# A change to a kernel

A Trainium2 kernel in raw Bass. Each change is traced through the code before it is run; then its result is given, and at the end why.

## The inputs

The reference program's inputs, by name, type and shape:

~~~text
x: float32 [64, 64, 128]
ctx_1024: float32 [64, 64, 128]
g_xattn: float32 [1]
g_ffn: float32 [1]
L0_ffn_shared_w1: float32 [512, 128]
L0_ffn_shared_w2: float32 [128, 512]
L0_ffn_experts_w1: float32 [8, 512, 128]
L0_ffn_experts_w2: float32 [8, 128, 512]
L0_ffn_gate_w: float32 [8, 128]
~~~

## The kernel

This version passes the check below. Parts that the changes do not touch are left out, as marked.

~~~python
import concourse.bass as bass
from concourse import mybir
from contextlib import ExitStack
def flamingo_gated_moe(nc, xP, ctxT, g_both, sw1T, sw2T, w1T, w2T, gateT, outP):
    f32 = mybir.dt.float32
    bf16 = mybir.dt.bfloat16
    i32 = mybir.dt.int32
    u32 = mybir.dt.uint32
    ALU = mybir.AluOpType
    ACT = mybir.ActivationFunctionType
    AX = mybir.AxisListType.X
    ds = bass.ds
    P = 128
    S = 64
    D = 128
    T = xP.shape[1]
    H = sw1T.shape[1]
    E = w1T.shape[1] // H
    STRIP = gateT.shape[1]
    K = 2
    TILES = T // P
    HC = H // P
    G = 4
    GROUPS = TILES // G
    GW = G * D
    GS = G * S
    EPS = 1e-5
# ... lines 28 to 34 left out
    SEGMENTS = KINDS * E
# ... lines 36 to 58 left out
    POWERS2 = 4
    LAST = GROUPS - 1
    LATE = LAST - 1
# ... lines 62 to 79 left out
    LOADS = ((0, 1), (1, 2), (2, 4), (4, 6), (6, 8))
    load_of = [next(i for i, (a, b) in enumerate(LOADS) if a <= g < b) for g in range(GROUPS)]
    stack = ExitStack()
    with stack:
# ... lines 84 to 87 left out
        x_dram = nc.dram_tensor("expert_rows", ((E + 1) * REGION, ROW), f32, kind="Internal").ap()
        y_dram = nc.dram_tensor("y_rows", (K * T + PADS * P, D), f32, kind="Internal").ap()
        y_by_token = [y_dram[k * T:(k + 1) * T, :].rearrange("(p c) d -> p (c d)", p=P) for k in range(K)]
        xres = sb("xres", [P, T])
        kT = sb("kT", [D, T])
        nT = sb("nT", [D, T])
        n = sb("n", [P, TILES, ROW])
        pad = sb("pad", [P, PADS, ROW])
        sw1 = sb("sw1", [D, H])
        sw2 = sb("sw2", [P, HC * D])
        w2 = sb("w2", [P, E * HC * D])
        w1_ring = sb("w1_ring", [D, W_RING, H])
        gT = sb("gT", [D, STRIP])
        strips = sb("strips", [P, P])
        ident = sb("ident", [P, P])
        mask = sb("mask", [P, S])
        ident_b = sb("ident_b", [P, P], bf16)
        ident_s = sb("ident_s", [P, G, S], bf16)
        before = sb("before", [P, P], bf16)
# ... lines 107 to 114 left out
        tanh_g = sb("tanh_g", [P, 2])
        stats = sb("stats", [P, 2, 2, G, 6])
        mv = sb("mv", [P, GROUPS + 3, 2, G, 2])
        var_eps = sb("var_eps", [P, GROUPS + 3, 2, G])
        rstd = sb("rstd", [P, GROUPS + 3, 2, G])
        shift = sb("shift", [P, GROUPS + 3, 2, G])
        neg_mean = sb("neg_mean", [P, GROUPS + 3, 2, G])
        half_bits = sb("half_bits", [P, 2, 2, G], i32)
        square = sb("square", [P, 2, 2, G])
        minus_half = sb("minus_half", [P, G])
# ... lines 125 to 128 left out
        sT = sb("sT", [P, 2, HC, GW])
        pick = sb("pick", [P, GROUPS, G, K, E])
# ... lines 131 to 135 left out
        slot = sb("slot", [P, TILES, K], i32)
        second_at = sb("second_at", [P, (GROUPS - GB) * G])
        offset_at = sb("offset_at", [P, (GROUPS - GB) * G, E])
        offset = sb("offset", [P, (GROUPS - GB) * G])
# ... lines 140 to 147 left out
        rows = sb("rows", [P, SEGMENTS])
# ... lines 149 to 166 left out
        gate = sb("gate", [P, USED])
        dest = sb("dest", [P, USED], i32)
        x_ring = sb("x_ring", [P, X_RING, ROW])
        xT = sb("xT", [D, X_SETS, SET * P])
        hT = sb("hT", [P, H_SLOTS, H])
        y = sb("y", [P, Y_RING, D])
        bank = [stack.enter_context(nc.psum_tensor(f"bank{i}", [P, 512], f32)) for i in range(8)]
        ps_q, ps_n = bank[1], bank[2]
        ps_s = [bank[0], bank[4], bank[7], bank[5], bank[0], bank[7], bank[0], bank[7]]
        COPIED = (4, 5)
        ps_warm = bank[3]
        ps_logit, ps_pos = bank[3][:, 3 * P:3 * P + G * STRIP], bank[3][:, G * E:(1 + PARTS) * G * E]
        ps_strips = bank[2][:, 0:P]
        ps_gc = bank[3][:, (1 + PARTS) * G * E:(1 + PARTS) * G * E + E]
        ps_early = bank[3][:, (1 + PARTS) * G * E + E:(1 + PARTS) * G * E + 2 * E]
        ps_so, ps_sup = [bank[4], bank[7]] * (LATE // 2) + [bank[0]], [bank[5], bank[6]]
        ps_last_sup, ps_last_so = [bank[1], bank[2], bank[5], bank[6]], [bank[1], bank[2]]
        ps_x = bank[0]
        shared = kT
        second_rows = [nT[:, g * GW:(g + 1) * GW] for g in range(LAST)] + [q[:, 0]]
# ... lines 187 to 191 left out
        x_in = [sem(f"x_in{i}") for i in range(len(LOADS))]
        ctx_in = [sem(f"ctx_in{i}") for i in range(len(LOADS))]
        sw_in = sem("sw_in")
        sw2_in = sem("sw2_in")
        w2_in = sem("w2_in")
        tanh_done = sem("tanh_done")
        s_psum = sem("s_psum")
        scores_done = sem("scores_done")
        scores_copied = sem("scores_copied")
        warm_ready = sem("warm_ready")
        stats1_part = sem("stats1_part")
        stats1_done = sem("stats1_done")
        shift1_done = sem("shift1_done")
        q_done = sem("q_done")
        attn_psum = sem("attn_psum")
        x1_done = sem("x1_done")
        stats2_part = sem("stats2_part")
        stats2_done = sem("stats2_done")
        rstd2_done = sem("rstd2_done")
        shift2_done = sem("shift2_done")
        pairs_done = sem("pairs_done")
        n_done = sem("n_done")
        nT_psum = sem("nT_psum")
        nT_done = sem("nT_done")
# ... lines 216 to 233 left out
        sup_psum = sem("sup_psum")
# ... lines 235 to 247 left out
        y_loaded = [[sem(f"y_loaded{k}_{g}") for g in range(GROUPS)] for k in range(K)]
        last_y_loaded = [sem(f"last_y_loaded{half}") for half in range(2)]
# ... lines 250 to 254 left out
        def at_least(eng, semaphore, value):
            if value > 0:
                eng.wait_ge(semaphore, value)
# ... lines 258 to 261 left out
        def ps_up(b):
            return bank[bank_of(b, UP_BANKS)]
        def ps_y(b):
            return bank[bank_of(b, Y_BANKS)][:, 0:D]
        def group(g):
            return slice(g * GW, (g + 1) * GW)
        def tile(g, t):
            return slice(g * GW + t * D, g * GW + (t + 1) * D)
        def half_cols(half):
# ... lines 271 to 278 stand in the diff
            return max((a for a in range(g) if ps_s[a] is ps_s[g]), default=None)
        def first(g):
            return g, 1
        def second(g):
            return g + 2, 0
        block = stack.enter_context(nc.Block())
        @block.sync
        def _(sp):
            def load_tokens(i):
                a, b = LOADS[i]
                sp.dma_start(xres[:, a * GW:b * GW], xP[:, a * GW:b * GW]).then_inc(x_in[i], 16)
# ... lines 290 to 295 left out
            sp.wait_ge(x_in[1], 16)
            load_tokens(2)
            sp.dma_start(sw1[:, :], sw1T).then_inc(sw_in, 16)
# ... lines 299 to 303 left out
            for half in range(2):
                cols = slice(half * E * H // 2, (half + 1) * E * H // 2)
                sp.dma_start(w2[:, cols], w2T[:, cols]).then_inc(w2_in, 16)
# ... lines 307 to 315 left out
            def load_w1(i):
# ... lines 317 to 322 left out
                at_least(sp, up_psum, last_with(first_of(i - W_RING)) + 1 if i >= W_RING else 0)
                sp.dma_start(w1_ring[:, slot_w], w1T[:, ds(at, H)]).then_inc(w1_in[slot_w], 16)
            def load_x(s):
                at_least(sp, xT_psum, s - X_SETS + 1)
                at_least(sp, gap_done, s - X_SETS + 1)
# ... lines 328 to 337 left out
            def store(g):
                sp.wait_ge(out_done, g + 1)
                sp.dma_start(outP[:, group(g)], xres[:, group(g)]).then_inc(stored, 16)
# ... lines 341 to 350 left out
            early_y = [(k, g) for g in range(GB) for k in range(K)] + [(0, g) for g in range(GB, GROUPS)]
# ... lines 352 to 380 left out
            sp.dma_start(second_rows[LAST][:, half_cols(0)], y_by_token[1][:, last_cols(0)]).then_inc(last_y_loaded[0], 16)
            for g in range(GC, LAST):
                load_y(1, g)
            for g in range(GC, LAST):
                store(g)
            sp.wait_ge(last_added, 2)
            sp.dma_start(outP[:, last_cols(1)], xres[:, last_cols(1)]).then_inc(stored, 16)
            sp.wait_ge(stored, 16 * (GROUPS + 1))
        @block.gpsimd
        def _(pool):
            step = [0]
            def chained(instruction):
                step[0] += 1
                instruction.then_inc(pool_steps, 1)
                pool.wait_ge(pool_steps, step[0])
            chained(pool.memset(minus_half[:, :], -0.5))
            chained(pool.memset(ident[:, :], 0.0))
            chained(pool.affine_select(out=ident[:, :], in_=ident[:, :], compare_op=ALU.not_equal, fill=1.0,
# ... lines 399 to 403 left out
            for half in range(P // S):
                chained(pool.affine_select(out=ident_s[:, :, :], in_=ident_s[:, :, :], compare_op=ALU.not_equal, fill=1.0,
                                           base=-half * S, pattern=[[0, G], [-1, S]], channel_multiplier=1))
            chained(pool.memset(mask[:, :], 1.0))
            chained(pool.affine_select(out=mask[:, :], in_=mask[:, :], compare_op=ALU.is_ge, fill=0.0,
                                       base=S, pattern=[[1, S]], channel_multiplier=-1))
# ... lines 410 to 425 stand in the diff
                                           base=0, pattern=[[1, P]], channel_multiplier=-1))
                chained(pool.memset(ones[:, :], 1.0))
                chained(pool.affine_select(out=not_before[:, :], in_=ones[:, :], compare_op=ALU.is_ge, fill=0.0,
                                           base=0, pattern=[[-1, P]], channel_multiplier=1))
                chained(pool.iota(n[:, :, ID], pattern=[[1, TILES]], base=0, channel_multiplier=TILES,
# ... lines 431 to 443 left out
                chained(pool.iota(pad[:, :, ID], pattern=[[P, PADS]], base=K * T, channel_multiplier=1,
                                  allow_small_or_imprecise_dtypes=True))
                pool.memset(unused[:, 0:1], 0.0).then_inc(consts_ready, 1)
            def scatter_x(g, t, k):
                i = g * G + t
# ... lines 449 to 458 stand in the diff
            norm2(1)
            for g in range(GROUPS):
                pool.wait_ge(slots_done, g + 1)
                for i, (t, k) in enumerate([(t, k) for t in range(G) for k in range(K if g < GB else 1)]):
                    scatter_x(g, t, k)
                    if (g, i) == (0, 1):
                        norm2(2)
                    elif (g, i) == (0, 6):
                        norm2(3)
            later = [(g, t) for g in range(GB, GROUPS) for t in range(G)]
# ... lines 469 to 474 left out
            for b in range(USED):
                scatter_y(b)
                if b == 0:
                    pool.wait_ge(slots_done, GROUPS + 1)
# ... lines 479 to 482 left out
        def _(act):
            act.dma_start(kT[:, 0:GW], ctxT[:, 0:GW]).then_inc(ctx_in[0], 16)
            act.dma_start(kT[:, GW:2 * GW], ctxT[:, GW:2 * GW]).then_inc(ctx_in[1], 16)
            act.dma_start(tanh_g[:, :], g_both).then_inc(g_in, 16)
            act.dma_start(gT[:, :], gateT).then_inc(gT_in, 16)
# ... lines 488 to 505 stand in the diff
                    act.activation(n[:, g * G + t, 0:D], xres[:, tile(g, t)], ACT.Identity,
                                   bias=shift[:, slot, kind, t:t + 1], scale=rstd[:, slot, kind, t:t + 1]).then_inc(n_done, 1)
# ... lines 508 to 515 stand in the diff
                at_least(act, logit_psum, g)
                act.activation(strips[:, :], ps_strips, ACT.Copy).then_inc(strips_done, 1)
            def shared_silu(i):
                g = i // HC
                act.wait_ge(sup_psum, i + 1)
                at_least(act, sdown_done, g - 1)
                act.activation(sT[:, g % 2, i % HC], ps_sup[i % 2][:, :], ACT.Silu).then_inc(sT_done, 1)
            def copy_shared(g):
                act.wait_ge(sdown_done, g + 1)
                act.activation(shared[:, group(g)], ps_so[g][:, :], ACT.Copy, scale=tanh_g[:, 1:2]).then_inc(shared_out, 1)
            def tanh_gates():
                act.wait_ge(g_in, 16)
                act.activation(tanh_g[:, :], tanh_g[:, :], ACT.Tanh).then_inc(tanh_done, 1)
                act.wait_ge(tanh_done, 1)
                act.activation(half_g[:, :], tanh_g[:, 1:2], ACT.Copy, scale=0.5).then_inc(tanh_done, 1)
                act.wait_ge(tanh_done, 2)
            centre_and_scale(0, 0)
            centre_and_scale(0, 1)
            tanh_gates()
            centre_and_scale(1, 0)
# ... lines 536 to 542 stand in the diff
            shared_silu(0)
            copy_scores(4)
            centre_and_scale(3, 0)
            copy_scores(5)
            shared_silu(1)
            shared_silu(2)
# ... lines 549 to 552 left out
            evacuate_nT(1)
# ... lines 554 to 562 left out
            evacuate_nT(2)
# ... lines 564 to 572 left out
            evacuate_nT(3)
# ... lines 574 to 584 left out
            evacuate_nT(4)
# ... lines 586 to 594 left out
            evacuate_nT(5)
# ... lines 596 to 601 left out
            evacuate_nT(6)
# ... lines 603 to 608 left out
            evacuate_nT(7)
# ... lines 610 to 616 left out
            def set_gates(s):
                act.wait_ge(gap_done, s + 1)
                cols = slice(sets[s][0], last_of(s))
                act.activation(tanh_gap[:, cols], gap[:, cols], ACT.Tanh, scale=0.5).then_inc(gate_done, 1)
                act.wait_ge(gate_done, 2 * s + 1)
                act.activation(gate[:, cols], tanh_gap[:, cols], ACT.Identity, bias=half_g[:, :], scale=half_g[:, :])\
                    .then_inc(gate_done, 1)
            def silu(b):
                act.wait_ge(up_psum, b + 1)
                at_least(act, y_psum, last_with(b - H_SLOTS) + 1 if b >= H_SLOTS else 0)
                act.activation(hT[:, b % H_SLOTS], ps_up(b)[:, :], ACT.Silu).then_inc(hT_done, 1)
            def evacuate_y(b):
                act.wait_ge(y_psum, b + 1)
                at_least(act, scattered[b % Y_RING], 16 * (b // Y_RING))
                act.wait_ge(gate_done, 2 * (set_of[b] + 1))
                act.activation(y[:, b % Y_RING], ps_y(b), ACT.Copy, scale=gate[:, b:b + 1]).then_inc(y_done, 1)
# ... lines 633 to 640 left out
            act.wait_ge(sdown_done, LAST - 1)
            for c in range(HC):
                act.wait_ge(sup_psum, HC * LAST + c + 1)
                act.activation(sT[:, LAST % 2, c], ps_last_sup[c][:, :], ACT.Silu).then_inc(sT_done, 1)
            for j in range(Y_RING):
                act.wait_ge(scattered[j], 16 * len(range(j, USED, Y_RING)))
            act.dma_start(second_rows[LAST][:, half_cols(1)], y_by_token[1][:, last_cols(1)]).then_inc(last_y_loaded[1], 16)
            act.wait_ge(last_added, 1)
            act.dma_start(outP[:, last_cols(0)], xres[:, last_cols(0)]).then_inc(stored, 16)
        @block.vector
        def _(dve):
            step = [0]
            def chained(instruction):
                step[0] += 1
                instruction.then_inc(route, 1)
                dve.wait_ge(route, step[0])
            def mean_variance(g, slot_kind, which, part_done):
                slot, kind = slot_kind
                for t in range(G):
                    dve.bn_stats(stats[:, which, g % 2, t, :], xres[:, tile(g, t)]).then_inc(part_done, 1)
                dve.wait_ge(part_done, G * (2 * g + 1))
# ... lines 662 to 671 stand in the diff
                if g < GROUPS // 2:
                    for_power(first(g)).then_inc(stats1_done, 1)
            def norms(slots, kinds):
                out, var = rstd[:, slots, kinds], var_eps[:, slots, kinds]
                bits, sq = half_bits[:, :, kinds], square[:, :, kinds]
                chained(dve.tensor_scalar(var, mv[:, slots, kinds, :, 1], EPS, None, ALU.add))
                chained(dve.tensor_scalar(bits, var.bitcast(i32), 1, None, ALU.logical_shift_right))
                chained(dve.tensor_scalar(out.bitcast(i32), bits, -1.0, float(0x5f3759df), ALU.mult, ALU.add))
                for _ in range(3):
                    chained(dve.tensor_tensor(sq, out, out, ALU.mult))
                    chained(dve.scalar_tensor_tensor(out=sq, in0=sq, scalar=-0.5, in1=var, op0=ALU.mult, op1=ALU.mult))
                    chained(dve.scalar_tensor_tensor(out=out, in0=sq, scalar=1.5, in1=out, op0=ALU.add, op1=ALU.mult))
                return dve.scalar_tensor_tensor(out=shift[:, slots, kinds], in0=mv[:, slots, kinds, :, 0], scalar=-1.0,
                                                in1=out, op0=ALU.mult, op1=ALU.mult)
            def mask_scores(g):
                if g == 0:
                    dve.wait_ge(consts_ready, 1)
                if g in COPIED:
                    dve.wait_ge(scores_copied, COPIED.index(g) + 1)
                else:
                    dve.wait_ge(s_psum, g + 1)
                from_ = masked(g) if g in COPIED else ps_s[g][:, 0:GS]
# ... lines 694 to 706 stand in the diff
            def add_shared(g):
                dve.wait_ge(shared_out, g + 1)
                dve.tensor_tensor(xres[:, group(g)], xres[:, group(g)], shared[:, group(g)], ALU.add).then_inc(shared_done, 1)
            def choose(g):
                tiles = slice(g * G, (g + 1) * G)
# ... lines 712 to 726 left out
                if g < GB:
                    chained(dve.tensor_tensor(to_add[:, 0:E, 1:].rearrange("p e t -> p t e"), pick[:, g, :, 0], pick[:, g, :, 1],
                                              ALU.add))
# ... lines 730 to 732 left out
                dve.tensor_tensor_scan(so_far[:, 0:apart].rearrange("p e t -> p (e t)"),
                                       restart[:, 0:apart].rearrange("p e t -> p (e t)"),
                                       to_add[:, 0:apart].rearrange("p e t -> p (e t)"), 0.0, ALU.mult, ALU.add)\
                    .then_inc(so_far_done, 1)
            def place(g):
                tiles = slice(g * G, (g + 1) * G)
# ... lines 739 to 745 left out
                if g < GB:
                    dve.tensor_tensor(placed[:, :, :, :], pick[:, g], at.unsqueeze(2).to_broadcast([P, G, K, E]), ALU.mult)\
                        .then_inc(pos_read, 1)
                else:
                    dve.tensor_tensor(placed[:, :, :, :].rearrange("p t k e -> p t (k e)"),
                                      pick[:, g].rearrange("p t k e -> p t (k e)"), at, ALU.mult).then_inc(pos_read, 1)
                dve.wait_ge(pos_read, g + 1)
                if g < GB:
                    dve.tensor_reduce(slot[:, tiles, :], placed[:, :, :, :], AX, ALU.max).then_inc(slots_done, 1)
                else:
                    dve.tensor_reduce(slot[:, tiles, 0], placed[:, :, 0, :], AX, ALU.max).then_inc(slots_done, 1)
# ... lines 757 to 761 left out
            def place_second():
                chained(dve.tensor_tensor(offset_at[:, :, :], pick[:, GB:, :, 1, :].rearrange("p g t e -> p (g t) e"),
                                          count[:, 0:E].unsqueeze(1).to_broadcast([P, (GROUPS - GB) * G, E]), ALU.mult))
                chained(dve.tensor_reduce(offset[:, :], offset_at[:, :, :], AX, ALU.add))
                dve.tensor_tensor(slot[:, GB * G:, 1], second_at[:, :], offset[:, :], ALU.add).then_inc(slots_done, 1)
            def whole_blocks(segments, shift):
                chained(dve.tensor_scalar(rows_i[:, segments], rows_i[:, segments], shift, shift, ALU.logical_shift_right,
                                          ALU.logical_shift_left))
                chained(dve.tensor_copy(rows[:, segments], rows_i[:, segments]))
            def look_up(lo, hi, segments, moved):
# ... lines 772 to 776 left out
                chained(dve.tensor_tensor(as_table(steps), as_table(passed),
                                          expert_step[:, 0:segments].unsqueeze(1).to_broadcast([P, used, segments]), ALU.mult))
                chained(dve.tensor_reduce(expert_of[:, lo:hi], as_table(steps), AX, ALU.add))
                chained(dve.tensor_tensor(as_table(gained), as_table(passed)[0:1],
                                          gain[0:1, 0:segments].unsqueeze(1).to_broadcast([1, used, segments]), ALU.mult))
                chained(dve.tensor_reduce(row_f[:, lo:hi], as_table(gained), AX, ALU.add))
                if moved is None:
                    chained(dve.tensor_tensor(row_at[:, lo:hi], row_f[:, lo:hi], block_start[0:1, lo:hi], ALU.add))
                else:
                    chained(dve.scalar_tensor_tensor(out=row_at[:, lo:hi], in0=row_f[:, lo:hi], scalar=moved,
                                                     in1=block_start[0:1, lo:hi], op0=ALU.add, op1=ALU.add))
                dve.tensor_scalar(weight_at[:, lo:hi], expert_of[0:1, lo:hi], float(E - 1), float(H), ALU.min, ALU.mult)\
                    .then_inc(tables_done, 1)
            def tables_early():
                dve.wait_ge(consts_ready, 3)
                chained(dve.tensor_copy(rows_i[:, 0:E], count_early[:, :]))
                whole_blocks(slice(0, E), P_SHIFT + 1)
                chained(dve.tensor_scalar(gain[:, 0:E], rows[:, 0:E], -1.0, float(REGION), ALU.mult, ALU.add))
                chained(dve.tensor_tensor_scan(upto[:, 0:E], ones_s[:, 0:E], rows[:, 0:E], 0.0, ALU.mult, ALU.add))
                look_up(0, EARLY, E, None)
            def early_rows():
                chained(dve.tensor_scalar(capped[:, 1:], upto[:, 0:E], float(EARLY * P), None, ALU.min))
                chained(dve.tensor_tensor(taken[:, :], capped[:, 1:], capped[:, 0:E], ALU.subtract))
                chained(dve.tensor_scalar(base[:, :], taken[:, 0:1], -float(EARLY * P), None, ALU.add))
                chained(dve.tensor_tensor(starts[:, 0:E], region_row[:, 0:E], taken[:, :], ALU.add))
            def tables_full():
                chained(dve.tensor_copy(rows_i[:, 0:E], count[:, 0:E]))
                whole_blocks(slice(0, E), P_SHIFT + 1)
                chained(dve.tensor_tensor(length[:, 0:E], rows[:, 0:E], taken[:, :], ALU.subtract))
                chained(dve.tensor_tensor(gain[:, 0:E - 1], starts[:, 1:E], starts[:, 0:E - 1], ALU.subtract))
                chained(dve.tensor_tensor(gain[:, 0:E - 1], gain[:, 0:E - 1], length[:, 0:E - 1], ALU.subtract))
                chained(dve.tensor_tensor_scan(upto[:, 0:E], ones_s[:, 0:E], length[:, 0:E], float(EARLY * P), ALU.mult, ALU.add))
                look_up(EARLY, FULL, E, base[0:1, :])
            def region_ends():
                first, total = slice(0, E), slice(2 * E, 3 * E)
                chained(dve.tensor_copy(until[:, first], count[:, 0:E]))
                chained(dve.tensor_tensor(until[:, E:2 * E], count[:, 0:E], count_gc[:, :], ALU.add))
                chained(dve.tensor_tensor(until[:, total], count[:, 0:E], count[:, E:], ALU.add))
                dve.tensor_tensor(end_row[:, :], until[0:1, total], region_row[0:1, 0:E], ALU.add).then_inc(end_row_done, 1)
            def tables_rest():
                chained(dve.tensor_scalar(rows_i[:, E:], until[:, :], float(P - 1), None, ALU.add))
                whole_blocks(slice(E, SEGMENTS), P_SHIFT)
                chained(dve.tensor_tensor(length[:, E:], rows[:, E:], rows[:, 0:SEGMENTS - E], ALU.subtract))
                chained(dve.tensor_tensor(starts[:, E:SEGMENTS], region_row[:, :], rows[:, 0:SEGMENTS - E], ALU.add))
                chained(dve.tensor_tensor(gain[:, :], starts[:, 1:], starts[:, 0:SEGMENTS], ALU.subtract))
                chained(dve.tensor_tensor(gain[:, :], gain[:, :], length[:, :], ALU.subtract))
                chained(dve.tensor_tensor_scan(upto[:, :], ones_s[:, :], length[:, :], float(EARLY * P), ALU.mult, ALU.add))
# ... lines 824 to 828 left out
            dve.memset(ones_s[:, :], 1.0)
            dve.memset(starts[:, SEGMENTS:], float(E * REGION))
            dve.memset(capped[:, 0:1], 0.0)
            dve.memset(expert_step[:, :], 1.0)
            chained(dve.memset(pad[:, :, :], 0.0))
# ... lines 834 to 846 stand in the diff
            mask_scores(3)
            statistics2(1)
            statistics1(4)
            choose(0)
            residual(2)
            place(0)
            statistics2(2)
            mask_scores(4)
            statistics1(5)
            mask_scores(5)
            norms(slice(4, 6), slice(1, 2)).then_inc(pairs_done, 1)
            mask_scores(6)
            residual(3)
            mask_scores(7)
            statistics2(3)
            statistics1(6)
            residual(4)
            choose(1)
            place(1)
            residual(5)
            statistics2(4)
            statistics2(5)
            statistics1(7)
            norms(slice(6, 8), slice(0, 2)).then_inc(pairs_done, 1)
            choose(2)
            place(2)
            residual(6)
            statistics2(6)
            choose(3)
            residual(7)
            place(3)
            statistics2(7)
            choose(4)
            norms(slice(8, 10), slice(0, 1)).then_inc(pairs_done, 1)
# ... lines 881 to 886 left out
            def copy_xT(s):
                blocks = len(sets[s])
                dve.wait_ge(xT_psum, s + 1)
                at_least(dve, up_psum, last_of(s - X_SETS) if s >= X_SETS else 0)
                dve.tensor_copy(xT[:, s % X_SETS, 0:blocks * P], ps_x[:, 0:blocks * P]).then_inc(xT_done, 1)
            def gate_gaps(s):
                blocks = len(sets[s])
                cols = slice(sets[s][0], last_of(s))
                ring = slice(s % X_SETS * SET, s % X_SETS * SET + blocks)
                chained(dve.tensor_tensor(is_second[:, cols], x_ring[:, ring, AT + 1].bitcast(u32), expert_of[:, cols], ALU.is_equal))
                chained(dve.tensor_tensor(margin[:, cols], x_ring[:, ring, TOP], x_ring[:, ring, TOP + 1], ALU.subtract))
                chained(dve.scalar_tensor_tensor(out=dest[:, cols], in0=is_second[:, cols], scalar=float(T),
                                                 in1=x_ring[:, ring, ID], op0=ALU.mult, op1=ALU.add))
                chained(dve.tensor_scalar(side[:, cols], is_second[:, cols], -2.0, 1.0, ALU.mult, ALU.add))
                dve.tensor_tensor(gap[:, cols], side[:, cols], margin[:, cols], ALU.mult).then_inc(gap_done, 1)
            def add_first(g):
                dve.wait_ge(y_loaded[0][g], 16)
                dve.tensor_tensor(xres[:, group(g)], xres[:, group(g)], kT[:, group(g)], ALU.add).then_inc(half_done, 1)
            def add_second(g):
                dve.wait_ge(half_done, g + 1)
                dve.wait_ge(y_loaded[1][g], 16)
                dve.tensor_tensor(xres[:, group(g)], xres[:, group(g)], second_rows[g], ALU.add).then_inc(out_done, 1)
            choose(LAST)
            copy_xT(0)
            place(LAST)
# ... lines 912 to 931 left out
            def add_last_half(half):
                cols = last_cols(half)
                dve.wait_ge(last_y_loaded[half], 16)
                dve.wait_ge(half_done, GROUPS + half)
                dve.tensor_tensor(xres[:, cols], xres[:, cols], second_rows[LAST][:, half_cols(half)], ALU.add)\
                    .then_inc(half_done, 1)
            def add_last_shared(half):
                cols = last_cols(half)
                dve.wait_ge(half_done, GROUPS + 1 + half)
                dve.wait_ge(sdown_done, GROUPS + half)
                dve.scalar_tensor_tensor(out=xres[:, cols], in0=ps_last_so[half][:, half_cols(half)], scalar=tanh_g[:, 1:2],
                                         in1=xres[:, cols], op0=ALU.mult, op1=ALU.add).then_inc(last_added, 1)
            def add_late():
                dve.wait_ge(half_done, LATE + 1)
                dve.wait_ge(y_loaded[1][LATE], 16)
                dve.tensor_tensor(xres[:, group(LATE)], xres[:, group(LATE)], second_rows[LATE], ALU.add)\
                    .then_inc(late_summed, 1)
            def add_late_shared():
                dve.wait_ge(late_summed, 1)
                dve.wait_ge(sdown_done, LATE + 1)
                dve.scalar_tensor_tensor(out=xres[:, group(LATE)], in0=ps_so[LATE][:, :], scalar=tanh_g[:, 1:2],
                                         in1=xres[:, group(LATE)], op0=ALU.mult, op1=ALU.add).then_inc(out_done, 1)
            for g in range(GB, GROUPS):
# ... lines 955 to 964 left out
        def _(pe):
            def score(g):
                pe.wait_ge(ctx_in[load_of[g]], 16)
# ... lines 968 to 971 left out
                elif scored_in_bank_of(g) is not None:
                    pe.wait_ge(scores_done, scored_in_bank_of(g) + 1)
                pe.matmul(ps_s[g][:, 0:GS], ident_b[:, :], ident_s[:, :, :].rearrange("p t d -> p (t d)"), start=True, stop=False,
                          skip_group_check=True)
                for t in range(G):
                    for half in range(P // S):
                        at = g * GW + t * P + half * S
                        k_s = kT[:, at:at + S]
                        last = pe.matmul(ps_s[g][half * S:(half + 1) * S, t * S:(t + 1) * S], k_s, k_s, start=False,
                                         stop=(t == G - 1), skip_group_check=True)
# ... lines 982 to 988 stand in the diff
                    for half in range(P // S):
# ... lines 990 to 1006 stand in the diff
            def logits(g):
                pe.wait_ge(strips_done, g + 1)
                at_least(pe, pos_read, g)
                pe.transpose(ps_logit, strips[:, :], ident[:, :]).then_inc(logit_psum, 1)
            def positions(g):
# ... lines 1012 to 1019 left out
                last = pe.matmul(out, ones[:, :], share, start=False, stop=True)
                if g == GB - 1:
                    last = pe.matmul(ps_early, ones[:, :], so_far[:, 0:E, G], start=True, stop=True)
                if g == GC - 1:
                    last = pe.matmul(ps_gc, ones[:, :], so_far[:, E:, G], start=True, stop=True)
                last.then_inc(pos_psum, 1)
            def counts():
                pe.wait_ge(pos_read, GROUPS)
# ... lines 1028 to 1041 stand in the diff
                if (g, t) == (0, 0):
                    pe.wait_ge(sw2_in, 16)
                    pe.wait_ge(scores_done, 2)
                if (g, t) == (1, 0):
                    pe.wait_ge(scores_done, 8)
                at_least(pe, shared_out, g - 1)
                for c in range(HC):
                    last = pe.matmul(ps_so[g][:, cols], sT[:, g % 2, c, cols], sw2[:, c * D:(c + 1) * D],
                                     start=(c == 0), stop=(c == HC - 1))
                if t == G - 1:
                    last.then_inc(sdown_done, 1)
            def keep_warm(times):
                for _ in range(times):
                    pe.matmul(ps_warm[:, :], warm[:, 0:P], warm[:, :], start=True, stop=True)
            pe.wait_ge(warm_ready, 1)
            keep_warm(8)
            score(0)
            score(1)
# ... lines 1060 to 1072 stand in the diff
            shared_up(2)
            positions(0)
            score(6)
            shared_up(3)
            score(7)
            shared_down(0, 0)
# ... lines 1079 to 1083 left out
            shared_up(4)
            logits(1)
            shared_up(5)
            shared_down(0, 3)
            transpose_n(2)
            shared_up(6)
            apply_scores(4)
            shared_up(7)
# ... lines 1092 to 1095 left out
            shared_up(8)
            shared_up(9)
            shared_down(1, 1)
            logits(2)
            shared_up(10)
            shared_down(1, 2)
            transpose_n(3)
            shared_up(11)
# ... lines 1104 to 1106 left out
            shared_up(12)
            shared_up(13)
            apply_scores(6)
            positions(2)
            shared_up(14)
# ... lines 1112 to 1117 left out
            shared_up(15)
            logit_strips(4)
            positions(3)
            shared_up(16)
            shared_down(3, 0)
            shared_up(17)
            logits(4)
            shared_up(18)
# ... lines 1126 to 1128 left out
            shared_up(19)
# ... lines 1130 to 1132 left out
            shared_up(20)
            shared_up(21)
# ... lines 1135 to 1138 left out
            shared_up(22)
            shared_up(23)
# ... lines 1141 to 1143 left out
            shared_up(24)
            logits(6)
            shared_down(4, 3)
            shared_up(25)
# ... lines 1148 to 1150 left out
            def transpose_rows(s):
                if s == 0:
                    pe.wait_ge(scores_done, GROUPS)
                at_least(pe, xT_done, s)
                for i, b in enumerate(sets[s]):
# ... lines 1156 to 1158 left out
                    last = pe.transpose(ps_x[:, i * P:(i + 1) * P], x_ring[:, j, 0:D], ident[:, :])
                last.then_inc(xT_psum, 1)
            weight_reg = [pe.alloc_register(f"pe_weight{i}") for i in range(4)]
            def set_weights(b):
                pe.reg_load(weight_reg[b % 4], weight_at[0:1, b:b + 1])
            def up(b):
                s = set_of[b]
                w = weights_of(b)
                pe.wait_ge(xT_done, s + 1)
                pe.wait_ge(w1_in[w % W_RING], 16 * (w // W_RING + 1))
# ... lines 1169 to 1177 stand in the diff
                width = 2 * P if b < FULL else P
                for j in range(H // width):
                    c = (b % 2) * (HC // 2) + j if b < FULL else j
                    last = pe.matmul(ps_up(b)[:, j * width:(j + 1) * width],
                                     w1_ring[:, w % W_RING, c * P:(c + 1) * P],
                                     xT[:, s % X_SETS, i * P:i * P + width], start=True, stop=True)
                last.then_inc(up_psum, 1)
            def hidden(b, c):
                if b < FULL:
                    at = (c % (HC // 2)) * 2 * P + (b % 2) * P
                    return hT[:, (b - b % 2 + c // (HC // 2)) % H_SLOTS, at:at + P]
                return hT[:, b % H_SLOTS, c * P:(c + 1) * P]
            def down(b):
# ... lines 1191 to 1194 left out
                elif bank_of(b, Y_BANKS) == 3:
# ... lines 1196 to 1198 left out
                for c in range(HC):
                    last = pe.matmul(ps_y(b), hidden(b, c), w2[:, ds(at + c * D, D)],
                                     start=(c == 0), stop=(c == HC - 1))
                last.then_inc(y_psum, 1)
            positions(6)
            logit_strips(7)
            shared_up(26)
# ... lines 1206 to 1209 left out
            shared_up(27)
# ... lines 1211 to 1232 left out
            for c in range(HC):
                pe.matmul(ps_last_sup[c][:, :], sw1[:, c * P:(c + 1) * P], nT[:, group(LAST)], start=True, stop=True)\
                    .then_inc(sup_psum, 1)
# ... lines 1236 to 1238 left out
            for t in range(G):
                half = t // (G // 2)
                cols = slice(t * P, (t + 1) * P)
                for c in range(HC):
                    if t == 0:
                        pe.wait_ge(sT_done, HC * LAST + c + 1)
                    last = pe.matmul(ps_last_so[half][:, cols], sT[:, LAST % 2, c, cols], sw2[:, c * D:(c + 1) * D],
                                     start=(c == 0), stop=(c == HC - 1))
                if t % (G // 2) == G // 2 - 1:
                    last.then_inc(sdown_done, 1)
def kernel(**inputs):
# ... lines 1250 to 1252 left out
    P = 128
    x = np.asarray(inputs["x"])
    B, S, D = x.shape
    T = B * S
    w1, w2 = np.asarray(inputs["L0_ffn_experts_w1"]), np.asarray(inputs["L0_ffn_experts_w2"])
    sw1, sw2 = np.asarray(inputs["L0_ffn_shared_w1"]), np.asarray(inputs["L0_ffn_shared_w2"])
    E, H, _ = w1.shape
    laid_out = {
        "xP": x.reshape(T // P, P, D).transpose(1, 0, 2).reshape(P, T),
        "ctxT": np.asarray(inputs["ctx_1024"]).reshape(T, D).T,
        "g_both": np.broadcast_to(np.stack([np.asarray(inputs["g_xattn"])[0], np.asarray(inputs["g_ffn"])[0]]), (P, 2)),
        "sw1T": sw1.T,
        "sw2T": sw2.reshape(D, H // P, P).transpose(2, 1, 0).reshape(P, H),
        "w1T": w1.transpose(2, 0, 1).reshape(D, E * H),
        "w2T": w2.reshape(E, D, H // P, P).transpose(3, 0, 2, 1).reshape(P, E * H),
# ... lines 1268 to 1279 left out
~~~

## The check

Each version is built for the chip and then run in the instruction-level simulator with its race detector on. The run must end, and the outputs must be finite and agree with the reference within bounds. A version can fail by a data race, a semaphore race, a deadlock, NaN or inf, wrong values, a read of memory that it has not written, or a refusal by the build. The simulator fills memory that was never written with NaN and refuses most reads of bytes that still belong to an earlier tile. The race detector takes semaphore waits and drains, with what follows from them, as order. Queue order serves between TensorE's matmuls and transposes, except in the row-tile case below; on another engine it does not order a compute instruction's write after an earlier compute instruction's read, whatever the distance. It also counts as data races, when nothing orders them, two engines on one PSUM bank and 32-partition quadrant, reads included; two matmuls from different row tiles of one tiling mode into one bank and quadrant; and two Pool instructions in which different Q7 cores both read or both write the same 16 partitions, the cores being counted from each operand's start partition. A wait on an engine's compute instruction covers its earlier compute instructions. Most reads of SBUF or PSUM bytes last written under another tensor's name are refused, padding included.

## Change 1, to the kernel above

~~~diff
--- before.py
+++ after.py
@@ -271,8 +271,12 @@
             return slice(half * GW // 2, (half + 1) * GW // 2)
         def last_cols(half):
             return slice(LAST * GW + half * GW // 2, LAST * GW + (half + 1) * GW // 2)
-        def in_range(g):
-            return 0 <= g < GROUPS
+        def steps_to(g):
+            return g + 2
+        def tiles_of(half):
+            return range(half * G // 2, (half + 1) * G // 2)
+        def norms_of(half):
+            return slice(half * G // 2, (half + 1) * G // 2)
         def masked(g):
             return scores[:, g] if g < 2 else hT[:, g - 2, 0:GS]
         def scored_in_bank_of(g):
@@ -410,16 +414,23 @@
             chained(pool.affine_select(out=mask[0:S, :], in_=mask[0:S, :], compare_op=ALU.is_ge, fill=0.0,
                                        base=0, pattern=[[1, S]], channel_multiplier=-1))
             pool.memset(unused[:, 0:1], 0.0).then_inc(consts_ready, 1)
-            def norm(slot_kind, done):
+            def norm(slot_kind, some, done):
                 slot, kind = slot_kind
-                chained(pool.tensor_tensor(rstd[:, slot, kind], var_eps[:, slot, kind], minus_half[:, :], ALU.pow))
-                pool.tensor_tensor(shift[:, slot, kind], neg_mean[:, slot, kind], rstd[:, slot, kind], ALU.mult).then_inc(done, 1)
+                chained(pool.tensor_tensor(rstd[:, slot, kind, some], var_eps[:, slot, kind, some], minus_half[:, some], ALU.pow))
+                pool.tensor_tensor(shift[:, slot, kind, some], neg_mean[:, slot, kind, some], rstd[:, slot, kind, some],
+                                   ALU.mult).then_inc(done, 1)
+            def norm1_half(half):
+                pool.wait_ge(stats1_done, half + 1)
+                norm(first(0), norms_of(half), shift1_done)
+            def norm2_half(half):
+                pool.wait_ge(stats2_done, half + 1)
+                norm(second(0), norms_of(half), shift2_done)
             def norm1(g):
-                pool.wait_ge(stats1_done, g + 1)
-                norm(first(g), shift1_done)
+                pool.wait_ge(stats1_done, steps_to(g))
+                norm(first(g), slice(0, G), shift1_done)
             def norm2(g):
-                pool.wait_ge(stats2_done, g + 1)
-                norm(second(g), shift2_done)
+                pool.wait_ge(stats2_done, steps_to(g))
+                norm(second(g), slice(0, G), shift2_done)
             def routing_constants():
                 chained(pool.memset(before[:, :], 1.0))
                 chained(pool.affine_select(out=before[:, :], in_=before[:, :], compare_op=ALU.is_gt, fill=0.0,
@@ -449,10 +460,12 @@
                 pool.indirect_dma_start(out=x_dram[:, :],
                                         out_offset=bass.IndirectOffsetOnAxis(ap=slot[:, i, k:k + 1], axis=0),
                                         in_=n[:, i, :], in_offset=None).then_inc(x_scattered[stage_of(g, k)], 16)
-            norm1(0)
+            norm1_half(0)
+            norm1_half(1)
             norm1(1)
+            norm2_half(0)
+            norm2_half(1)
             routing_constants()
-            norm2(0)
             norm1(2)
             norm1(3)
             block_constants()
@@ -488,18 +501,23 @@
             act.preload_act_table(ACT.Silu)
             def centre_and_scale(g, half):
                 slot, kind = first(g)
-                if g < GROUPS // 2:
-                    act.wait_ge(shift1_done, g + 1)
+                if g == 0:
+                    act.wait_ge(shift1_done, half + 1)
+                elif g < GROUPS // 2:
+                    act.wait_ge(shift1_done, steps_to(g))
                 else:
                     act.wait_ge(pairs_done, g // 2 - 1)
-                at_least(act, attn_psum, g - 1)
+                if g > 1:
+                    act.wait_ge(attn_psum, steps_to(g - 2))
                 for t in range(half * G // 2, (half + 1) * G // 2):
                     act.activation(q[:, g % 2, t * D:(t + 1) * D], xres[:, tile(g, t)], ACT.Identity,
                                    bias=shift[:, slot, kind, t:t + 1], scale=rstd[:, slot, kind, t:t + 1]).then_inc(q_done, 1)
             def normalise(g, half):
                 slot, kind = second(g)
-                if g < POWERS2:
-                    act.wait_ge(shift2_done, g + 1)
+                if g == 0:
+                    act.wait_ge(shift2_done, half + 1)
+                elif g < POWERS2:
+                    act.wait_ge(shift2_done, steps_to(g))
                 else:
                     act.wait_ge(pairs_done, g // 2)
                 for t in range(half * G // 2, (half + 1) * G // 2):
@@ -508,8 +526,11 @@
             def copy_scores(g):
                 act.wait_ge(s_psum, g + 1)
                 act.activation(masked(g), ps_s[g][:, 0:GS], ACT.Copy).then_inc(scores_copied, 1)
+            def evacuate_first_nT(half):
+                act.wait_ge(nT_psum, half + 1)
+                act.activation(nT[:, half_cols(half)], ps_n[:, half_cols(half)], ACT.Copy).then_inc(nT_done, 1)
             def evacuate_nT(g):
-                act.wait_ge(nT_psum, g + 1)
+                act.wait_ge(nT_psum, steps_to(g))
                 act.activation(nT[:, group(g)], ps_n[:, :], ACT.Copy).then_inc(nT_done, 1)
             def evacuate_strips(g):
                 act.wait_ge(strips_psum, g + 1)
@@ -536,7 +557,8 @@
             centre_and_scale(1, 1)
             normalise(0, 0)
             normalise(0, 1)
-            evacuate_nT(0)
+            evacuate_first_nT(0)
+            evacuate_first_nT(1)
             centre_and_scale(2, 0)
             evacuate_strips(0)
             centre_and_scale(2, 1)
@@ -662,10 +684,31 @@
                 for t in range(G):
                     dve.bn_aggr(mv[:, slot, kind, t, :], stats[:, which, g % 2, t, :]).then_inc(part_done, 1)
                 dve.wait_ge(part_done, G * (2 * g + 2))
-            def for_power(slot_kind):
+            def half_mean_variance(half, slot_kind, which, part_done):
                 slot, kind = slot_kind
-                dve.tensor_scalar(neg_mean[:, slot, kind], mv[:, slot, kind, :, 0], -1.0, None, ALU.mult)
-                return dve.tensor_scalar(var_eps[:, slot, kind], mv[:, slot, kind, :, 1], EPS, None, ALU.add)
+                for t in tiles_of(half):
+                    dve.bn_stats(stats[:, which, 0, t, :], xres[:, tile(0, t)]).then_inc(part_done, 1)
+                dve.wait_ge(part_done, G * half + G // 2)
+                for t in tiles_of(half):
+                    dve.bn_aggr(mv[:, slot, kind, t, :], stats[:, which, 0, t, :]).then_inc(part_done, 1)
+                dve.wait_ge(part_done, G * (half + 1))
+            def for_power(slot_kind, some=slice(0, G)):
+                slot, kind = slot_kind
+                dve.tensor_scalar(neg_mean[:, slot, kind, some], mv[:, slot, kind, some, 0], -1.0, None, ALU.mult)
+                return dve.tensor_scalar(var_eps[:, slot, kind, some], mv[:, slot, kind, some, 1], EPS, None, ALU.add)
+            def half_statistics1(half):
+                dve.wait_ge(x_in[load_of[0]], 16)
+                half_mean_variance(half, first(0), 0, stats1_part)
+                for_power(first(0), norms_of(half)).then_inc(stats1_done, 1)
+            def half_residual(half):
+                dve.wait_ge(tanh_done, 1)
+                dve.wait_ge(attn_psum, half + 1)
+                dve.scalar_tensor_tensor(out=xres[:, half_cols(half)], in0=ps_q[:, half_cols(half)], scalar=tanh_g[:, 0:1],
+                                         in1=xres[:, half_cols(half)], op0=ALU.mult, op1=ALU.add).then_inc(x1_done, 1)
+            def half_statistics2(half):
+                dve.wait_ge(x1_done, half + 1)
+                half_mean_variance(half, second(0), 1, stats2_part)
+                for_power(second(0), norms_of(half)).then_inc(stats2_done, 1)
             def statistics1(g):
                 dve.wait_ge(x_in[load_of[g]], 16)
                 mean_variance(g, first(g), 0, stats1_part)
@@ -694,13 +737,11 @@
                 dve.tensor_tensor(masked(g).rearrange("p (t d) -> p t d", d=S), from_.rearrange("p (t d) -> p t d", d=S),
                                   mask[:, :].unsqueeze(1).to_broadcast([P, G, S]), ALU.mult).then_inc(scores_done, 1)
             def residual(g):
-                if g == 0:
-                    dve.wait_ge(tanh_done, 1)
-                dve.wait_ge(attn_psum, g + 1)
+                dve.wait_ge(attn_psum, steps_to(g))
                 dve.scalar_tensor_tensor(out=xres[:, group(g)], in0=ps_q[:, :], scalar=tanh_g[:, 0:1],
                                          in1=xres[:, group(g)], op0=ALU.mult, op1=ALU.add).then_inc(x1_done, 1)
             def statistics2(g):
-                dve.wait_ge(x1_done, g + 1)
+                dve.wait_ge(x1_done, steps_to(g))
                 mean_variance(g, second(g), 1, stats2_part)
                 if g < POWERS2:
                     for_power(second(g)).then_inc(stats2_done, 1)
@@ -834,13 +875,16 @@
             dve.memset(expert_step[:, :].rearrange("p (i e) -> p i e", e=E)[:, :, E - 1], float(1 - E))
             chained(dve.memset(pad[:, :, AT:AT + RANKED], -1.0))
             dve.memset(expert_step[:, SEGMENTS - 1:], 0.0).then_inc(cleared, 1)
-            statistics1(0)
+            half_statistics1(0)
+            half_statistics1(1)
+            mask_scores(0)
             statistics1(1)
-            mask_scores(0)
+            half_residual(0)
+            half_statistics2(0)
+            half_residual(1)
+            half_statistics2(1)
             mask_scores(1)
             mask_scores(2)
-            residual(0)
-            statistics2(0)
             statistics1(2)
             statistics1(3)
             residual(1)
@@ -982,7 +1026,8 @@
                 last.then_inc(s_psum, 1)
             def apply_scores(g):
                 pe.wait_ge(scores_done, g + 1)
-                at_least(pe, x1_done, g)
+                if g > 0:
+                    pe.wait_ge(x1_done, steps_to(g - 1))
                 for t in range(G):
                     pe.wait_ge(q_done, G * g + t + 1)
                     cols = slice(t * P, (t + 1) * P)
@@ -990,17 +1035,21 @@
                         rows = slice(half * S, (half + 1) * S)
                         last = pe.matmul(ps_q[rows, cols], masked(g)[rows, t * S:(t + 1) * S], q[rows, g % 2, cols],
                                          start=True, stop=True)
+                    if g == 0 and t == G // 2 - 1:
+                        last.then_inc(attn_psum, 1)
                 last.then_inc(attn_psum, 1)
             def transpose_n(g):
                 at_least(pe, strips_done, g)
                 for t in range(G):
                     pe.wait_ge(n_done, G * g + t + 1)
                     last = pe.transpose(ps_n[:, t * P:(t + 1) * P], n[:, g * G + t, 0:D], ident[:, :])
+                    if g == 0 and t == G // 2 - 1:
+                        last.then_inc(nT_psum, 1)
                 last.then_inc(nT_psum, 1)
             def logit_strips(g):
                 if g == 0:
                     pe.wait_ge(gT_in, 16)
-                pe.wait_ge(nT_done, g + 1)
+                pe.wait_ge(nT_done, steps_to(g))
                 for t in range(G):
                     last = pe.matmul(ps_strips[t * STRIP:(t + 1) * STRIP, :], gT[:, :], nT[:, tile(g, t)], start=True, stop=True)
                 last.then_inc(strips_psum, 1)
@@ -1028,14 +1077,20 @@
                 pe.matmul(ps_pos[:, 0:PARTS * E], ones[:, :], so_far[:, :, G], start=True, stop=True)\
                     .then_inc(count_psum, 1)
             def shared_up(i):
-                if i == 0:
-                    pe.wait_ge(sw_in, 16)
-                    pe.wait_ge(scores_done, 4)
-                pe.wait_ge(nT_done, i // HC + 1)
+                pe.wait_ge(nT_done, steps_to(i // HC))
                 at_least(pe, sT_done, i - 1)
                 c = i % HC
                 pe.matmul(ps_sup[i % 2][:, :], sw1[:, c * P:(c + 1) * P], nT[:, group(i // HC)],
                           start=True, stop=True).then_inc(sup_psum, 1)
+            def shared_up_half(i, half):
+                if (i, half) == (0, 0):
+                    pe.wait_ge(sw_in, 16)
+                    pe.wait_ge(scores_done, 4)
+                pe.wait_ge(nT_done, half + 1)
+                last = pe.matmul(ps_sup[i][:, half_cols(half)], sw1[:, i * P:(i + 1) * P], nT[:, half_cols(half)],
+                                 start=True, stop=True)
+                if half == 1:
+                    last.then_inc(sup_psum, 1)
             def shared_down(g, t):
                 cols = slice(t * P, (t + 1) * P)
                 pe.wait_ge(sT_done, HC * (g + 1))
@@ -1060,13 +1115,15 @@
             score(2)
             apply_scores(0)
             score(3)
+            keep_warm(2)
             apply_scores(1)
-            keep_warm(5)
             transpose_n(0)
+            shared_up_half(0, 0)
+            shared_up_half(0, 1)
             logit_strips(0)
-            shared_up(0)
+            shared_up_half(1, 0)
+            shared_up_half(1, 1)
             logits(0)
-            shared_up(1)
             score(4)
             apply_scores(2)
             score(5)
@@ -1169,9 +1226,9 @@
                 if earlier(b, UP_BANKS) >= 0:
                     pe.wait_ge(hT_done, earlier(b, UP_BANKS) + 1)
                 elif bank_of(b, UP_BANKS) == 1:
-                    pe.wait_ge(x1_done, GROUPS)
+                    pe.wait_ge(x1_done, steps_to(LAST))
                 elif bank_of(b, UP_BANKS) == 2:
-                    pe.wait_ge(nT_done, GROUPS)
+                    pe.wait_ge(nT_done, steps_to(LAST))
                 else:
                     pe.wait_ge(sT_done, HC * LAST)
                 i = first_of(w) - sets[s][0]
~~~

### Trace

1. The hunks in order.
- Helpers: `in_range` goes. `steps_to(g)` = g + 2, `tiles_of(half)` and `norms_of(half)` come.
- Pool `norm` takes a slice `some`. `norm1_half`/`norm2_half` wait on `stats1_done`/`stats2_done` and raise `shift1_done`/`shift2_done`. `norm1`/`norm2` wait for `steps_to(g)`.
- Pool order: two halves of norm1, `norm1(1)`, two halves of norm2, then `routing_constants()`.
- Activation: `centre_and_scale` and `normalise` get per-half waits for group 0. `attn_psum` and `shift` counts move by one.
- Activation: `evacuate_first_nT(half)` reads `ps_n` (bank 2) and writes `nT`. It is called twice in place of `evacuate_nT(0)`.
- Vector: `half_mean_variance`, `for_power` with `some`, `half_statistics1`, `half_residual` (reads `ps_q`, bank 1) and `half_statistics2`.
- Vector: waits of `residual` and `statistics2` move to `steps_to(g)`, and the opening order changes.
- TensorE: `apply_scores(0)` raises `attn_psum` after t = 1 and after t = 3. `transpose_n(0)` does the same with `nT_psum`.
- TensorE: `shared_up_half`, a new opening order, and `up` waits with `steps_to(LAST)`.

2. Counts of `stats1_done`, `stats2_done` and the shifts. The halves raise `stats1_done` to 1 and 2, and `statistics1(1)` to 3 = `steps_to(1)`. `norm1(3)` waits 5, reached by `statistics1(3)`. `stats2_done` runs 1, 2, then 3 at `statistics2(1)` and 5 at `statistics2(3)`. `shift1_done` has 1 and 2 from Pool, then 3 from `norm1(1)`, which `centre_and_scale(1, ...)` awaits. `shift2_done` follows the same pattern. These agree.

3. Part counters. `half_mean_variance(0)` makes two `bn_stats` increments and waits `G * 0 + 2` = 2, then two `bn_aggr` and waits 4. Half 1 waits 6 and 8. `mean_variance(1)` then waits `4 * 3` = 12 and 16, which is 8 + 4 and 8 + 8. `for_power` reads `mv` tiles 0:2 or 2:4 only after those waits. Closed.

4. Pool operands. For `some` = 0:2 the pow reads `var_eps[:, slot, kind, 0:2]` and `minus_half[:, 0:2]`, both [P, 2], and writes `rstd` [P, 2]. `minus_half` is filled by the first chained memset. The shift multiply reads `rstd` after the wait inside `chained`. All operands start at partition 0, so each Q7 core keeps its own 16 partitions. Closed.

5. Counts of `attn_psum`, `x1_done`, `nT_psum`, `nT_done`. `apply_scores(0)` gives 1 and 2, and `apply_scores(g)` gives g + 2. `centre_and_scale(2, 0)` waits `steps_to(0)` = 2, so both halves of group 0 have been read from `q[:, 0]` before it is overwritten. `x1_done` is 2 after both half residuals, and `apply_scores(1)` waits `steps_to(0)` = 2 before it overwrites bank 1. `x1_done` and `nT_done` both total 2 + 7 = 9, and `up` waits `steps_to(7)` = 9. The counts hold.

6. Does the new order deadlock? Vector runs both half statistics, `mask_scores(0)`, `statistics1(1)` and then `half_residual(0)`, which needs `tanh_done` 1 and `attn_psum` 1. Activation reaches `tanh_gates()` after `centre_and_scale(0, 1)`, which needs `shift1_done` 2, already fed by Vector. TensorE needs `scores_done` 1 and `q_done` 1 and 2. `shared_up_half(0, 0)` needs `scores_done` 4, that is `mask_scores(3)`. Vector gets there after `residual(1)`, which needs `attn_psum` 3 from `apply_scores(1)`, issued earlier on TensorE. No cycle appears in the printed lines. Part of the body of `score` is left out.

7. What does `half_residual(0)` share with TensorE? `ps_q` is `bank[1]`, a [P, 512] f32 tensor. GW = 4 * 128 = 512, so the whole bank is one group's output. `half_residual(0)` waits `attn_psum, half + 1` = 1 and reads `ps_q[:, half_cols(0)]`, columns 0:256 on all 128 partitions. The value 1 comes from `if g == 0 and t == G // 2 - 1`, on the last matmul of t = 1. TensorE goes straight on to t = 2, `cols` = 256:384, and t = 3, writing `ps_q[rows, cols]` for rows 0:64 and 64:128. Those writes lie in bank 1 in all four quadrants.

8. Does anything order the t = 2 and t = 3 writes against that read? Before t = 2 TensorE waits only `q_done` 3, and before t = 3 `q_done` 4. Those come from Activation's `centre_and_scale(0, 1)`, which waits `shift1_done` 2. That goes back to `stats1_done` 2, raised by Vector before `half_residual(0)` is issued. So TensorE never waits for the read. In the other direction Vector waits only for 1, not 2, so it does not wait for t = 2 or t = 3. The `tanh_done` 1 wait does cover Activation's earlier q instructions, but it orders no TensorE matmul before the read. The columns are disjoint, yet the PSUM page of the Trainium skill states that a TensorE write and a VectorE read on one bank and quadrant collide at disjoint columns too. The check counts this as a data race. The suspicion stands.

9. Second place, bank 2. `transpose_n(0)` raises `nT_psum` after t = 1 and goes on to write `ps_n[:, 256:384]` and `ps_n[:, 384:512]` after `n_done` 3 and 4. Activation's `normalise(0, 1)` supplies these before it issues `evacuate_first_nT(0)`. That evacuation waits `nT_psum` 1 and reads `ps_n[:, 0:256]`. TensorE's two remaining transposes wait for nothing that follows the read, and the read does not wait for `nT_psum` 2. This is the same conflict with ScalarE, later in the run.

10. Do the other split accesses close? `shared_up_half(0, 0)` and `(0, 1)` both write `ps_sup[0]`, but only half 1 raises `sup_psum`, so `shared_silu(0)` reads after both. Half 0 reads `nT` columns 0:256 after `nT_done` 1. `logit_strips(0)` overwrites bank 2 after `nT_done` 2, when both evacuations are complete. `half_residual(1)` waits `attn_psum` 2, which covers all of `apply_scores(0)`, and `apply_scores(1)` waits `x1_done` 2. These close.

11. Weighing. The counts and shapes agree and no deadlock shows. The first fault is Vector reading bank 1 under `attn_psum` 1 while TensorE writes tiles 2 and 3 there. It is unordered on every schedule, because no wait links the two. The bank 2 case follows it. The forecast is a data race on a PSUM bank, met at `half_residual(0)`.

Verdict before the run: it fails with a data race (chance of passing: 4 in 100).

### Result

The version failed with a data race.

~~~text
PsumBankConflict: PSUM bank conflict (core 0): DVE READ(bank1) and the earlier PE WRITE(bank1) both use PSUM bank 1, partitions 0-31, and nothing orders them: the earlier instruction is PE instruction #42 and engine DVE is only synchronized with PE instructions through #39.
Prior Instruction I-3547 :  PE Matmult wait:S[q_done]>=4 out=[dt.float32@bank1_set+384:[[512, 64], [1, 128]]] in=[dt.float32@q_set+384:[[1024, 64], [1, 128]], dt.float32@scores_set+192:[[512, 64], [1, 64]]] start_tensor_calc=True stop_tensor_calc=True tile_size=(64, 64) tile_position=(0, 0) 
Current Instruction I-2651 : DVE TensorScalarPtr wait:S[attn_psum]>=1 out=[dt.float32@xres_set:[[4096, 128], [1, 256]]] in=[dt.float32@bank1_set:[[512, 128], [1, 256]], dt.float32@tanh_g_set:[[2, 128], [1, 1]], dt.float32@xres_set:[[4096, 128], [1, 256]]] op0=AluOpType.mult reverse0=False op1=AluOpType.add reverse1=False apply_transpose=False is_tensor_scalar_addr=False is_scalar_tensor_tensor=True is_tensor_tensor_scan=False negate_second_output=False  update:S[x1_done]++1
~~~

## Trying a fix

Steps 7 and 8 found this: DVE waits `attn_psum` 1, PE through #39, while #42 waits `q_done` 4 and writes bank 1 at column 384. Step 9 names bank 2's twin. Each second half needs its own bank; bank 6 stands idle until `shared_up_half(1, 0)`, so the early reads survive.

~~~diff
--- before.py
+++ after.py
@@ -173,4 +173,5 @@
         bank = [stack.enter_context(nc.psum_tensor(f"bank{i}", [P, 512], f32)) for i in range(8)]
         ps_q, ps_n = bank[1], bank[2]
+        first_q, first_n = [ps_q, bank[6]], [ps_n, bank[6]]
         ps_s = [bank[0], bank[4], bank[7], bank[5], bank[0], bank[7], bank[0], bank[7]]
         COPIED = (4, 5)
@@ -529,5 +530,5 @@
             def evacuate_first_nT(half):
                 act.wait_ge(nT_psum, half + 1)
-                act.activation(nT[:, half_cols(half)], ps_n[:, half_cols(half)], ACT.Copy).then_inc(nT_done, 1)
+                act.activation(nT[:, half_cols(half)], first_n[half][:, half_cols(half)], ACT.Copy).then_inc(nT_done, 1)
             def evacuate_nT(g):
                 act.wait_ge(nT_psum, steps_to(g))
@@ -704,5 +705,5 @@
                 dve.wait_ge(tanh_done, 1)
                 dve.wait_ge(attn_psum, half + 1)
-                dve.scalar_tensor_tensor(out=xres[:, half_cols(half)], in0=ps_q[:, half_cols(half)], scalar=tanh_g[:, 0:1],
+                dve.scalar_tensor_tensor(out=xres[:, half_cols(half)], in0=first_q[half][:, half_cols(half)], scalar=tanh_g[:, 0:1],
                                          in1=xres[:, half_cols(half)], op0=ALU.mult, op1=ALU.add).then_inc(x1_done, 1)
             def half_statistics2(half):
@@ -1031,8 +1032,9 @@
                 for t in range(G):
                     pe.wait_ge(q_done, G * g + t + 1)
+                    out = first_q[t // (G // 2)] if g == 0 else ps_q
                     cols = slice(t * P, (t + 1) * P)
                     for half in range(P // S):
                         rows = slice(half * S, (half + 1) * S)
-                        last = pe.matmul(ps_q[rows, cols], masked(g)[rows, t * S:(t + 1) * S], q[rows, g % 2, cols],
+                        last = pe.matmul(out[rows, cols], masked(g)[rows, t * S:(t + 1) * S], q[rows, g % 2, cols],
                                          start=True, stop=True)
                     if g == 0 and t == G // 2 - 1:
@@ -1043,5 +1045,6 @@
                 for t in range(G):
                     pe.wait_ge(n_done, G * g + t + 1)
-                    last = pe.transpose(ps_n[:, t * P:(t + 1) * P], n[:, g * G + t, 0:D], ident[:, :])
+                    out = first_n[t // (G // 2)] if g == 0 else ps_n
+                    last = pe.transpose(out[:, t * P:(t + 1) * P], n[:, g * G + t, 0:D], ident[:, :])
                     if g == 0 and t == G // 2 - 1:
                         last.then_inc(nT_psum, 1)
~~~

Both early reads now have a bank to themselves. Reuse of bank 6 is ordered: `n_done` 3 follows `shift2_done` 2, `stats2_done` 2 and `x1_done` 2 before the transposes, and `nT_done` 2 precedes `shared_up_half(1, 0)`. No semaphore count or allocation changes. The remaining risk is a left-out line that uses bank 6 early or still holds an old count; a pass is likely. Chance of passing: 87 in 100.

The patched version passed the check.

The run confirms that with tiles 2 and 3 of group 0 in `bank[6]` the check finds no conflict on banks 1, 2 or 6, and that the counts hold; the patched version was not run on a chip. It cures the fault with no added wait, and both early reads stay. `bank[6]` is no longer free before `shared_up_half(1, 0)`. The bank 2 half was not tested alone. No other place to mend shows.

## Why change 1 failed

The rule that decides is by bank and quadrant: disjoint columns do not separate a TensorE write from another engine's read. In the starting kernel `attn_psum` and `nT_psum` rose once per group, after tile 3, so `residual(0)` and `evacuate_nT(0)` could read only when TensorE had finished writing that group to the bank, and the next writers, `apply_scores(1)` and `logit_strips(0)`, waited for those reads.

A chip is harmed whenever the accesses overlap in time: the PSUM page gives `PSUM_COLLISION`, status 1004 and mostly wrong read data, disjoint columns included.

The trace in hindsight. The forecast was right. Step 8 decided it: `half_residual(0)` waits only for `attn_psum` 1, and the `q_done` 3 and 4 waits lead back to Vector work issued before that read. The result settles the bank 1 pair only. Step 9's bank 2 pair was not reached as a message in the failing version; the patched version removes it by giving the second half's transposes another bank. Step 6 rests partly on the left-out lines of `score`; the patched version keeps the same issue order and ends, which supports its finding of no deadlock.

To carry over. When a completion signal is split so that a reader can start on half of a PSUM tile, check whether the producer's remaining writes go to the same bank and quadrants; disjoint columns do not separate them. If the second half moves to another bank, check that bank's next writer as well.
